# A change to a kernel

A Trainium2 kernel in raw Bass. Each change is traced through the code before it is run; then its result is given, and at the end why.

## The inputs

From the reference program:

~~~python
kernel_name = 'mk_vit_tower_d2_tok_img256_r4_8f6474'
~~~

The reference program's inputs, by name, type and shape:

~~~text
x: float32 [128, 1, 64, 1000]
L0_tok_weight: float32 [1600, 64]
L0_tok_bias: float32 [64]
L0_attn_Wq: float32 [64, 64]
L0_attn_Wk: float32 [64, 64]
L0_attn_Wv: float32 [64, 64]
L0_attn_Wo: float32 [64, 64]
L0_ffn_router_w1: float32 [64, 32]
L0_ffn_router_b1: float32 [32]
L0_ffn_router_w2: float32 [32, 6]
L0_ffn_router_b2: float32 [6]
L0_ffn_expert_w1: float32 [6, 64, 64]
L0_ffn_expert_b1: float32 [6, 64]
L0_ffn_expert_w2: float32 [6, 64, 64]
L0_ffn_expert_b2: float32 [6, 64]
L0_ffn_expert_w3: float32 [6, 64, 64]
L0_ffn_expert_b3: float32 [6, 64]
L1_attn_Wq_comp: float32 [64, 64]
L1_attn_Wkv_comp: float32 [64, 64]
L1_attn_Wqc: float32 [64, 48]
L1_attn_Wqr: float32 [64, 16]
L1_attn_Wkc: float32 [64, 48]
L1_attn_Wkr: float32 [64, 16]
L1_attn_Wv: float32 [64, 64]
L1_ffn_router_w: float32 [8, 64]
L1_ffn_w1: float32 [8, 64, 64]
L1_ffn_b1: float32 [8, 64]
L1_ffn_w2: float32 [8, 64, 64]
L1_ffn_b2: float32 [8, 64]
~~~

## The kernel

This version passes the check below. Parts that the changes do not touch are left out, as marked.

~~~python
from contextlib import ExitStack
import concourse.bass as bass
import numpy as np
from concourse import mybir
F32 = mybir.dt.float32
F32R = mybir.dt.float32r
BF16 = mybir.dt.bfloat16
ALU = mybir.AluOpType
ACT = mybir.ActivationFunctionType
AX_X = mybir.AxisListType.X
B = 128
R = 64
T = 1000
PW, SW = 25, 12
L = (T - PW) // SW + 1
D = 64
G = 8
NG = B // G
NPAIR = G // 2
HALF = NPAIR * L
E0, E1 = 6, 8
EP = 8
RH = 32
ROPE0 = 48
EPS = 1e-5
BIG = 1e30
CP = 32
NR = 3 * CP
UNIT = 16
NU = B // UNIT
# ... lines 31 to 36 stand in the diff
    count = np.maximum(l, 1).astype(np.float32)
    relu_mask = (l[:, None] <= l[None, :]).astype(np.float32) / count[None, :]
    causal_bias = np.where(l[None, :] <= l[:, None], 0.0, -BIG).astype(np.float32)
    half = (D - ROPE0) // 2
    theta = (np.float32(1.0) / np.power(np.float32(10000.0), np.arange(half, dtype=np.float32) / np.float32(half))).astype(np.float32)
    angle = (np.arange(L, dtype=np.float32)[:, None] * theta[None, :]).astype(np.float32)
    cos, sin = np.cos(angle).astype(np.float32), np.sin(angle).astype(np.float32)
    rope = np.zeros((2, 2, 2, D - ROPE0, L), np.float32)
    place = np.zeros((2, 2, 2, D - ROPE0, 2, D), np.float32)
    for r in range(D - ROPE0):
        rope[:, 0, :, r], rope[:, 1, :, r] = cos[:, r // 2], sin[:, r // 2]
        for s in (0, 1):
            place[:, 0, s, r, s, ROPE0 + r] = 1.0
            place[:, 1, s, r, s, ROPE0 + r + 1 - 2 * (r % 2)] = 1.0 - 2.0 * (r % 2)
    out = {
        "c_ident": np.eye(128, dtype=np.float32),
        "c_relu_mask": relu_mask,
# ... lines 54 to 69 left out
def in_groups(step, first=0):
    for g in range(first, NG):
        step(g)
def exists(g):
    return 0 <= g < NG
def wait(eng, sem, value):
    if value > 0:
        eng.wait_ge(sem, value)
# ... lines 78 to 80 left out
class Chain:
    def __init__(self, eng, sem):
        self.eng, self.sem, self.k = eng, sem, 0
# ... lines 84 to 86 left out
    def settle(self):
        if self.k:
            self.eng.wait_ge(self.sem, self.k)
# ... lines 90 to 94 left out
def slots(t, g):
    return t[:, g * G:g * G + G, :]
# ... lines 97 to 100 left out
def build(nc, A, out):
    with ExitStack() as ctx:
        def sb(name, shape, dt=F32):
            return ctx.enter_context(nc.sbuf_tensor(name, shape, dt))
        psum = ctx.enter_context(nc.psum_tensor("bank", [128, 8, 512], F32))
# ... lines 106 to 112 left out
        ident = sb("ident", [128, 128])
        ident16 = sb("ident16", [128, 128], BF16)
        def sem(name):
            return ctx.enter_context(nc.semaphore(name))
        attn = [relu_weights(nc, A, sb, sem, ident), rope_weights(nc, A, sb, sem, ident)]
# ... lines 118 to 123 left out
        with ExitStack() as inner:
            P = stage_patches(nc, A, inner, sem, banks, h, stats, ident, ident16, attn, moe, norm[0])
        Z = zeroed_tiles(sb, sem)
        R = stage_relu_attention(nc, ctx, sem, psum, h, stats, ident, attn, norm[0], norm[1], Z, P)
        with ExitStack() as inner:
            M = stage_moe(nc, inner, sem, psum, h, stats, ident, ident16, 0, moe[0], norm[1], norm[2], Z, R, None, moe[1])
            S = stage_rope_attention(nc, inner, sem, psum, h, stats, ident, attn[1], norm[2], norm[3], Z, M)
        with ExitStack() as inner:
            N = stage_moe(nc, inner, sem, psum, h, stats, ident, ident16, 1, moe[1], norm[3], None, Z, S, out, None)
        S.behind = N
        with nc.Block() as block:
            @block.sync
            def _(sp):
                P.sync(sp)
                N.sync(sp)
            @block.gpsimd
            def _(pool):
                for stage in (P, R, M, S, N):
                    stage.gpsimd(pool)
            @block.scalar
            def _(act):
                p, r, m, s, n = (stage.scalar(act) for stage in (P, R, M, S, N))
# ... lines 146 to 166 left out
            def _(pe):
                p, r, m, s, n = (stage.tensor(pe) for stage in (P, R, M, S, N))
# ... lines 169 to 208 left out
            def _(dve):
                p, r, m, s, n = (stage.vector(dve) for stage in (P, R, M, S, N))
# ... lines 211 to 234 left out
def zeroed_tiles(sb, sem):
    Z = Tiles()
    Z.v = [sb(f"v{p}", [128, NPAIR * 2 * D]) for p in range(4)]
    Z.pt = [sb(f"pt{p}", [128, G, L]) for p in (0, 1)]
    Z.cp = sb("cp", [L, 2 * G, 3, CP], BF16)
    Z.ct = [sb(f"ct{p}", [128, G, L], BF16) for p in (0, 1)]
    Z.rh = sb("rh", [2 * RH + 1, HALF])
    Z.pool_cleared, Z.dve_cleared = sem("z_pool_cleared"), sem("z_dve_cleared")
    return Z
def stage_patches(nc, A, stack, new_sem, banks, h, stats, ident, ident16, attn, moe, following):
    def sb(name, shape, dt=F32):
        return stack.enter_context(nc.sbuf_tensor(name, shape, dt))
    def sem(name):
        return new_sem(name)
    x = A["x"].rearrange("(k s) o r t -> (s o r) k t", s=2)
    image = [sb(f"image{p}", [128, NPAIR, T]) for p in range(3)]
    cols = [sb(f"cols{p}", [128, SW, UNIT // 2, NBLOCK]) for p in (0, 1)]
    weight = sb("tok_weight", [128, PW, D])
    bias = sb("tok_bias", [128, 1])
# ... lines 254 to 260 stand in the diff
    stored = sem("patches_stored")
    own = sem("patches_own")
    sum_bank = [banks[0:2], banks[2:4]]
    turn_bank = banks[4:6]
    w = A["L0_tok_weight"].rearrange("(r c) d -> r c d", c=PW)
    b1 = A["L0_tok_bias"].rearrange("(d a) -> d a", a=1)
    def sync(sp):
        def load(g):
            for q in (0, 1):
                sp.dma_start(image[g % 3][:, 2 * q:2 * q + 2, :], x[:, NPAIR * g + 2 * q:NPAIR * g + 2 * q + 2, :]).then_inc(loaded[g % 3][q], 16)
        for g in range(3):
            load(g)
        def step(g):
            if exists(g + 3):
                sp.wait_ge(parted, 2 * g + 2)
                load(g + 3)
        in_groups(step)
        for W in moe:
            W.load(sp)
    def gpsimd(pool):
        for W in (*attn, *moe):
            W.clear(pool)
        for f in range(AHEAD):
# ... lines 284 to 290 stand in the diff
        act.wait_ge(consts, 3 * 16)
        for u in range(NU):
            act.wait_ge(summed, u + 1)
            if u >= 2:
                act.wait_ge(turned, u - 1)
            for s in (0, 1):
                act.activation(fm[u % 2][s][:], sum_bank[u % 2][s][:, 0:HALF], ACT.Gelu, bias=bias[:]).then_inc(activated, 1)
            if u == 0:
                for W in attn:
                    W.load(act)
            yield
    def tensor(pe):
        pe.wait_ge(weights, 2 * 16)
        def turn(u):
            if u == 0:
                pe.wait_ge(consts, 3 * 16)
            if u >= 1:
                pe.wait_ge(stored, u)
            for s in (0, 1):
                pe.wait_ge(activated, 2 * u + 1 + s)
                for j in range(NPAIR):
                    mm = pe.transpose(turn_bank[s][0:L, 128 * j:128 * j + 128], fm[u % 2][s][:, L * j:L * j + L], ident[:])
            mm.then_inc(turned, 1)
        def window(u, c, s, t, j0, j1):
            m = c // SW
            return pe.matmul(sum_bank[u % 2][s][t * D:(t + 1) * D, L * j0:L * j1], weight[s * R:(s + 1) * R, c, :],
                             cols[u % 2][s * R:(s + 1) * R, c % SW, 2 * j0 + t:2 * j1:2, m:m + L],
# ... lines 318 to 329 stand in the diff
                    pe.wait_ge(activated, 2 * u - 2)
                for c in range(PW):
                    if u == NU - 1 and c == 9:
                        turn(u - 1)
                    if u == NU - 1 and c in (13, 18):
                        yield
                    for s in (0, 1):
                        for t in (0, 1):
                            mm = window(u, c, s, t, 0, NPAIR)
            mm.then_inc(summed, 1)
            if 1 <= u < NU - 1:
                turn(u - 1)
            if u in MULTIPLY_IN:
                k = MULTIPLY_IN.index(u)
                for i in (0, 1):
                    attn[i].multiply(pe, k, banks[6 + i])
            yield
        turn(NU - 1)
    def vector(dve):
        scale = following.scale(dve, 0)
        def part(g, q):
            u, k = g // 2, NPAIR * (g % 2) + 2 * q
            dve.wait_ge(loaded[g % 3][q], g // 3 * 16 + 16)
# ... lines 353 to 359 stand in the diff
            for s in (0, 1):
                ins = dve.tensor_copy(h[:, UNIT * u + s:UNIT * u + UNIT:2, :], turn_bank[s][0:L, :].rearrange("p (b d) -> p b d", d=D))
            ins.then_inc(stored, 1)
        def statistics(g):
            dve.wait_ge(stored, g // 2 + 1)
            for b in range(G):
                ins = dve.bn_stats(slot(stats, g, b), slot(h, g, b))
            ins.then_inc(following.counted, 1)
        for i in range(4):
            part(i // 2, i % 2)
        dve.wait_ge(consts, 3 * 16)
        dve.tensor_copy(ident16[:], ident[:]).then_inc(own, 1)
        for u in range(NU):
            if u + 1 < NU:
                for i in range(4):
                    part(2 * u + 2 + i // 2, i % 2)
            if u == NU - 2:
# ... lines 377 to 392 left out
    P = Tiles()
    P.sync, P.gpsimd, P.scalar, P.tensor, P.vector = sync, gpsimd, scalar, tensor, vector
    P.parted, P.activated, P.stored = parted, activated, stored
    return P
class LayerNorm:
# ... lines 398 to 413 left out
    def scale(self, dve, part):
        first, end = ((0,) + self.ends)[part:part + 2]
        cols = slice(G * first, G * end)
        even, odd = self.stats[:, cols, 1], self.stats[:, cols, 4]
        var, d, q = (self.tmp[:, i, cols] for i in range(3))
# ... lines 419 to 422 left out
        self.mark(dve.scalar_tensor_tensor(q, self.stats[:, cols, 2], EPS * D, self.stats[:, cols, 5], ALU.add, ALU.add))
        self.link(dve, dve.tensor_tensor(d, even, odd, ALU.subtract))
        yield
        self.mark(dve.scalar_tensor_tensor(self.mean[:, cols], d, -0.5, even, ALU.mult, ALU.add))
        self.link(dve, dve.scalar_tensor_tensor(var, d, float(n * n) / D / D, d, ALU.mult, ALU.mult))
        self.link(dve, dve.scalar_tensor_tensor(var, q, 1.0 / D, var, ALU.mult, ALU.add))
        yield
        self.link(dve, dve.tensor_scalar(d.bitcast(bits), var.bitcast(bits), 1, None, ALU.arith_shift_right))
        self.link(dve, dve.tensor_scalar(d.bitcast(bits), d.bitcast(bits), -1, 0x5F3759DF, ALU.mult, ALU.add))
# ... lines 432 to 435 left out
        self.link(dve, dve.scalar_tensor_tensor(q, q, -10.0 / 3, q, ALU.add, ALU.mult))
        self.link(dve, dve.scalar_tensor_tensor(d, q, 5.0, d, ALU.add, ALU.mult))
# ... lines 438 to 440 left out
        dve.scalar_tensor_tensor(self.rstd[:, cols], q, 1.5 * 0.375, d, ALU.add, ALU.mult).then_inc(self.scaled, 1)
# ... lines 442 to 447 left out
    def normalise(self, pool, g):
# ... lines 449 to 451 left out
        pool.tensor_tensor(self.centred[:], slots(self.h, g), mean.broadcast_to([L, G, D]), ALU.subtract).then_inc(self.shifted, 1)
        pool.wait_ge(self.shifted, g + 1)
        if self.halves:
            pool.tensor_tensor(self.rows(g).rearrange("p (j s) d -> p s j d", s=2), self.centred[:].rearrange("p (s j) d -> p s j d", s=2),
                               self.rstd[:, G * g:G * g + G].rearrange("p (s j) -> p s j", s=2).unsqueeze(3).broadcast_to([L, 2, NPAIR, D]),
# ... lines 457 to 459 left out
def relu_weights(nc, A, sb, sem, ident):
# ... lines 461 to 466 left out
    loaded, cleared, in_bank, placed = sem("ra_loaded"), sem("ra_cleared"), sem("ra_in_bank"), sem("ra_placed")
# ... lines 468 to 470 left out
    def load(eng):
        for i, n in enumerate(("L0_attn_Wq", "L0_attn_Wk", "L0_attn_Wv", "L0_attn_Wo")):
            eng.dma_start(raw[:, i, :], A[n]).then_inc(loaded, 16)
        eng.dma_start(W.mask[:], A["c_relu_mask"]).then_inc(loaded, 16)
    def multiply(pe, k, bank):
        if k == 0:
            pe.wait_ge(loaded, 5 * 16)
            for s in (0, 1):
                pe.matmul(bank[s * D:(s + 1) * D, s * D:(s + 1) * D], raw[:, 0, :], raw[:, 1, :], start=True, stop=True)
            pe.transpose(bank[0:D, 3 * D:4 * D], raw[:, 3, :], ident[0:D, 0:D]).then_inc(in_bank, 1)
        else:
            pe.wait_ge(placed, 3)
            for s in (0, 1):
                mm = pe.matmul(bank[s * D:(s + 1) * D, s * D:(s + 1) * D], raw[:, 2, :], wo_t[:], start=True, stop=True)
            mm.then_inc(in_bank, 1)
    def place(dve, k, bank):
        dve.wait_ge(cleared, 2)
        dve.wait_ge(in_bank, k + 1)
        for s in (0, 1):
            block = slice(s * D, (s + 1) * D)
            dve.tensor_copy((W.vo if k else W.qk)[block, block], bank[block, block]).then_inc(placed, 1)
        if k == 0:
            dve.tensor_copy(wo_t[:], bank[0:D, 3 * D:4 * D]).then_inc(placed, 1)
# ... lines 494 to 496 left out
def rope_weights(nc, A, sb, sem, ident):
# ... lines 498 to 505 left out
    loaded, cleared, in_bank, placed = sem("sa_loaded"), sem("sa_cleared"), sem("sa_in_bank"), sem("sa_placed")
    def clear(pool):
        pool.memset(W.w[:], 0.0).then_inc(cleared, 1)
    def load(eng):
        for i, n in enumerate(("L1_attn_Wq_comp", "L1_attn_Wkv_comp")):
            eng.dma_start(comp[:, i, :], A[n]).then_inc(loaded, 16)
        for i, n in enumerate(("L1_attn_Wqc", "L1_attn_Wkc")):
            eng.dma_start(heads[:, i, 0:ROPE0], A[n]).then_inc(loaded, 16)
        for i, n in enumerate(("L1_attn_Wqr", "L1_attn_Wkr")):
            eng.dma_start(heads[:, i, ROPE0:D], A[n]).then_inc(loaded, 16)
        eng.dma_start(heads[:, 2, :], A["L1_attn_Wv"]).then_inc(loaded, 16)
        eng.dma_start(W.rope[:], A["c_rope"]).then_inc(loaded, 16)
        eng.dma_start(W.place[:], A["c_place"]).then_inc(loaded, 16)
        eng.dma_start(W.bias[:], A["c_causal_bias"]).then_inc(loaded, 16)
    def multiply(pe, k, bank):
        if k == 0:
            pe.wait_ge(loaded, 10 * 16)
            for i in (0, 1):
                mm = pe.transpose(bank[0:D, D * i:D * i + D], comp[:, i, :], ident[0:D, 0:D])
            mm.then_inc(in_bank, 1)
        else:
            pe.wait_ge(placed, 1)
            for i in range(3):
                for s in (0, 1):
                    mm = pe.matmul(bank[s * D:(s + 1) * D, D * i:D * i + D], comp_t[:, min(i, 1), :], heads[:, i, :], start=True, stop=True)
            mm.then_inc(in_bank, 1)
    def place(dve, k, bank):
        dve.wait_ge(in_bank, k + 1)
        if k == 0:
            dve.tensor_copy(comp_t[:], bank[0:D, 0:2 * D].rearrange("p (i d) -> p i d", d=D)).then_inc(placed, 1)
            return
        dve.wait_ge(cleared, 1)
        for s in (0, 1):
            rows, cols = slice(s * D, (s + 1) * D), slice(s * D, (s + 1) * D)
            for i in (0, 1):
                dve.tensor_copy(W.w[rows, i, s * D:s * D + ROPE0], bank[rows, D * i:D * i + ROPE0]).then_inc(placed, 1)
                for a in (0, 1):
                    at = D * i + (2 * a + s) * (D - ROPE0)
                    dve.tensor_copy(W.w[rows, 2, at:at + D - ROPE0], bank[rows, D * i + ROPE0:D * i + D]).then_inc(placed, 1)
            dve.tensor_copy(W.w[rows, 3, cols], bank[rows, 2 * D:3 * D]).then_inc(placed, 1)
# ... lines 546 to 548 left out
def stage_relu_attention(nc, stack, new_sem, psum, h, stats, ident, weights, mine, following, Z, before):
    def sb(name, shape, dt=F32):
        return stack.enter_context(nc.sbuf_tensor(name, shape, dt))
    def sem(name):
        return new_sem("ra_" + name)
    xt = [sb(f"ra_xt{p}", [128, HALF]) for p in (0, 1)]
    q = [sb(f"ra_q{p}", [128, HALF]) for p in (0, 1)]
    W = weights[0]
# ... lines 557 to 569 left out
    added = sem("added")
    def gpsimd(pool):
        pool.wait_ge(before.parted, 4 * NU)
# ... lines 573 to 577 left out
        def step(f):
            wait(pool, x_turned, f - 2)
            mine.normalise(pool, f)
        for f in range(AHEAD, NG):
            step(f)
# ... lines 583 to 589 left out
    def scalar(act):
        def copy_x(g):
            act.wait_ge(x_turned, g + 1)
            act.activation(xt[g % 2][:], x_bank[:, 0:HALF], ACT.Copy).then_inc(x_ready, 1)
        def copy_qv(g):
            act.wait_ge(q_done, g + 1)
            wait(act, scored, g - 1)
            act.activation(q[g % 2][:], q_bank[:, 0:HALF], ACT.Copy).then_inc(q_ready, 1)
# ... lines 598 to 606 left out
        def step(g):
            if exists(g + 2):
                copy_x(g + 2)
            if exists(g + 1):
                copy_qv(g + 1)
        for g in range(NG):
            step(g)
            yield
    def tensor(pe):
        def turn(g):
# ... lines 617 to 620 left out
            for j in range(NPAIR):
                mm = pe.transpose(x_bank[:, L * j:L * j + L], mine.rows(g)[:, 2 * j:2 * j + 2, :], ident[0:L, 0:L])
            mm.then_inc(x_turned, 1)
        def project(g):
            if g == 0:
                for w in weights:
# ... lines 627 to 629 left out
            pe.matmul(q_bank[:, 0:HALF], W.qk[:], xt[g % 2][:], start=True, stop=True).then_inc(q_done, 1)
            wait(pe, v_ready, g)
            for j in range(NPAIR):
                mm = pe.matmul(v_bank[0:L, 128 * j:128 * j + 128], xt[g % 2][:, L * j:L * j + L], W.vo[:], start=True, stop=True)
            mm.then_inc(v_done, 1)
        def image(b):
            at = 128 * (b % NPAIR) + D * (b // NPAIR)
            return slice(at, at + D)
        def mix(g):
            pe.wait_ge(v_ready, g + 1)
            pe.wait_ge(weighed, g + 1)
            wait(pe, added, g - 1)
# ... lines 642 to 652 left out
        def score(g):
# ... lines 654 to 657 left out
            for j in range(NPAIR):
                at = slice(L * j, L * j + L)
                for s in (0, 1):
                    rows = slice(s * D, (s + 1) * D)
                    mm = pe.matmul(s_bank[:, NPAIR * s + j, :], xt[g % 2][rows, at], q[g % 2][rows, at], start=True, stop=True)
# ... lines 663 to 675 left out
    def vector(dve):
# ... lines 677 to 681 left out
        def add(g):
            dve.wait_ge(mixed, g + 1)
            dve.tensor_tensor(slots(h, g), o_bank[g % 2][0:L, :].rearrange("p (b d) -> p b d", d=D), slots(h, g), ALU.add).then_inc(added, 1)
        def statistics(g):
            dve.wait_ge(added, g + 1)
# ... lines 687 to 694 left out
        for g in range(NG):
# ... lines 696 to 699 left out
            if exists(g - 1):
                add(g - 1)
# ... lines 702 to 709 left out
        add(NG - 1)
    R = Tiles()
    R.gpsimd, R.scalar, R.tensor, R.vector = gpsimd, scalar, tensor, vector
    R.added = added
    return R
def stage_rope_attention(nc, stack, new_sem, psum, h, stats, ident, W, mine, following, Z, before):
    def sb(name, shape, dt=F32):
        return stack.enter_context(nc.sbuf_tensor(name, shape, dt))
    def sem(name):
        return new_sem("sa_" + name)
    w, rope, bias = W.w, W.rope, W.bias
    xt = [sb(f"sa_xt{p}", [128, HALF]) for p in (0, 1)]
    turned = sb("sa_turned", [128, NPAIR, L])
    qk = [sb(f"sa_qk{p}", [128, 2, HALF]) for p in (0, 1)]
# ... lines 724 to 732 left out
    qk_bank, p_bank = psum[:, 2:4, 0:HALF], psum[0:L, 4:6, 0:HALF]
# ... lines 734 to 754 left out
    added = sem("added")
    SCALE = float(D) ** -0.5
    S = Tiles()
    def gpsimd(pool):
        def step(f):
            wait(pool, x_turned, f - 2)
            mine.normalise(pool, f)
        in_groups(step, AHEAD)
# ... lines 763 to 765 left out
    def scalar(act):
        def copy_x(g):
            act.wait_ge(x_turned, g + 1)
            act.activation(xt[g % 2][:], xo_bank[:, 0:HALF], ACT.Copy).then_inc(x_ready, 1)
# ... lines 770 to 809 left out
    def tensor(pe):
        def turn(g):
# ... lines 812 to 814 left out
            for j in range(NPAIR):
                mm = pe.transpose(xo_bank[:, L * j:L * j + L], mine.rows(g)[:, 2 * j:2 * j + 2, :], ident[0:L, 0:L])
            mm.then_inc(x_turned, 1)
        def project(g):
            x = xt[g % 2][:]
# ... lines 820 to 824 left out
            pe.matmul(rv_bank[:, 0:HALF], w[:, 2, :], x, start=True, stop=True).then_inc(r_done, 1)
        def place(g):
            pe.wait_ge(r_turned, g + 1)
            for i in (0, 1):
                rows = slice(i * D, (i + 1) * D)
                mm = pe.matmul(qk_bank[:, i, :], W.place[rows, :], turned[rows].rearrange("p j l -> p (j l)"), start=False, stop=True)
            mm.then_inc(qk_done, 1)
        def project_v(g):
            pe.wait_ge(r_turned, g + 1)
            for j in range(NPAIR):
                mm = pe.matmul(rv_bank[0:L, 128 * j:128 * j + 128], xt[g % 2][:, L * j:L * j + L], w[:, 3, :], start=True, stop=True)
            mm.then_inc(v_done, 1)
        def score(g):
            pe.wait_ge(qk_ready, g + 1)
            wait(pe, biased, g)
            for j in range(NPAIR):
                at = slice(L * j, L * j + L)
                for s in (0, 1):
                    rows = slice(s * D, (s + 1) * D)
                    mm = pe.matmul(s_bank[:, NPAIR * s + j, :], qk[g % 2][rows, 0, at], qk[g % 2][rows, 1, at], start=True, stop=True)
            mm.then_inc(scored, 1)
        def turn_p(g):
            wait(pe, p_ready, g)
            pe.wait_ge(raised, G * g + G)
            if g == 0:
                pe.wait_ge(before.added, NG)
            for b in range(G):
                mm = pe.transpose(p_bank[:, b // NPAIR, L * (b % NPAIR):L * (b % NPAIR) + L], prob[g % 2][:, b, :], ident[0:L, 0:L])
            mm.then_inc(p_turned, 1)
        def image(b):
            at = 128 * (b % NPAIR) + D * (b // NPAIR)
            return slice(at, at + D)
# ... lines 857 to 901 left out
    def vector(dve):
        def rope_parts(g):
            dve.wait_ge(r_done, g + 1)
            wait(dve, qk_done, g)
            dve.tensor_tensor(turned[:], rv_bank[:, 0:HALF].rearrange("p (j l) -> p j l", l=L),
                              rope[:].unsqueeze(1).broadcast_to([128, NPAIR, L]), ALU.mult).then_inc(r_turned, 1)
        def mask(g):
            dve.wait_ge(scored, g + 1)
            wait(dve, raised, G * g - G)
            dve.tensor_tensor(masked[g % 2][:], s_bank, bias[:].unsqueeze(1).broadcast_to([L, G, L]), ALU.add).then_inc(biased, 1)
# ... lines 912 to 915 left out
        def add(g):
# ... lines 917 to 923 left out
            dve.tensor_tensor(slots(h, g), mixed_sb[:], slots(h, g), ALU.add).then_inc(added, 1)
# ... lines 925 to 928 left out
        def statistics(g):
            dve.wait_ge(added, g + 1)
# ... lines 931 to 937 left out
        for g in range(NG):
# ... lines 939 to 950 left out
            if exists(g - 1):
                add(g - 1)
# ... lines 953 to 961 left out
        add(NG - 1)
    S.gpsimd, S.scalar, S.tensor, S.vector = gpsimd, scalar, tensor, vector
    S.qk_ready, S.v_ready, S.biased, S.scaled, S.added = qk_ready, v_ready, biased, scaled, added
    return S
def moe_weights(nc, A, sb, sem, layer):
    last = layer == 1
    E = E1 if last else E0
# ... lines 969 to 990 left out
    W.loaded, W.cleared, W.prepared = sem(tag + "loaded"), sem(tag + "cleared"), sem(tag + "prepared")
# ... lines 992 to 997 left out
    def load(eng):
        def get(dst, src):
            W.n_loads += 1
            eng.dma_start(dst, src).then_inc(W.loaded, 16)
        w_in, b_in = A["L1_ffn_w1" if last else "L0_ffn_expert_w1"], A["L1_ffn_b1" if last else "L0_ffn_expert_b1"]
        w_out, b_out = A["L1_ffn_w2" if last else "L0_ffn_expert_w3"], A["L1_ffn_b2" if last else "L0_ffn_expert_b3"]
        eng.wait_ge(W.cleared, len(zeroed))
# ... lines 1005 to 1027 left out
    def prepare(dve):
# ... lines 1029 to 1034 left out
        dve.wait_ge(W.loaded, W.n_loads * 16)
        link(dve.tensor_copy(W.sel[:], W.sel_raw[:]))
        yield
        for j in range(3):
            src = W.bo_raw if j == 0 else W.bo_rest
            link(dve.tensor_copy(W.bo_part[:], src[:]))
            if j == 0:
                link(dve.tensor_scalar(W.bo_sum[:], W.bo_part[:], W.part[:, j:j + 1], None, ALU.mult))
            else:
                link(dve.scalar_tensor_tensor(W.bo_sum[:], W.bo_part[:], W.part[:, j:j + 1], W.bo_sum[:], ALU.mult, ALU.add))
            if j < 2:
                link(dve.tensor_tensor(W.bo_rest[:], src[:], W.bo_part[:], ALU.subtract))
# ... lines 1047 to 1051 left out
def stage_moe(nc, stack, new_sem, psum, h, stats, ident, ident16, layer, W, mine, following, Z, before, out, later):
    last = layer == 1
    E = E1 if last else E0
    NP = E // 2
    LAST = NP - 1
    FRONT = 4
# ... lines 1058 to 1075 left out
    def sem(name):
        return new_sem(f"m{layer}_{name}")
    xt = [sb(f"xt{p}", [128, HALF]) for p in range(FRONT + 2)]
    h1 = [sb(f"h1_{n}", [128, 2, HALF]) for n in range(RING)]
    h2 = None if last else [sb(f"h2_{n}", [128, 2, HALF]) for n in range(RING)]
    hm = [sb(f"hm{k}", [128, 2, HALF]) for k in range(NP)]
    osb = sb("osb", [128, HALF])
# ... lines 1083 to 1089 left out
    fin = [sb(f"fin{p}", [L, G, D]) for p in (0, 1)] if last else None
    if last:
        back, front, h1_bank, cb_bank = psum[:, 0, :], psum[:, 1, :], psum[:, 2:4, 0:HALF], psum[:, 6:8, 0:HALF]
        o_banks = [psum[:, 4, 0:HALF], psum[:, 5, 0:HALF]]
    else:
        h1_bank, cb_bank, h2_bank = psum[:, 0:2, 0:HALF], psum[:, 2:4, 0:HALF], psum[:, 6:8, 0:HALF]
        front = back = psum[:, 4, :]
# ... lines 1097 to 1099 left out
    def turn_bank(f):
        return psum[:, (0, 2, 3, 2, 0)[f], :] if last and f <= FRONT else front
# ... lines 1102 to 1105 left out
    r_ready = sem("r_ready")
    routed = sem("routed")
    lg_read = sem("lg_read")
    exp_a, exp_in, exp_b = sem("exp_a"), sem("exp_in"), sem("exp_b")
    cw_ready, rest_ready, rounded = sem("cw_ready"), sem("rest_ready"), sem("rounded")
    cp_ready = sem("cp_ready")
    c_turned = sem("c_turned")
    c_ready = sem("c_ready")
    h1_done, h1_ready = sem("h1_done"), sem("h1_ready")
    h2_done, h2_ready = sem("h2_done"), sem("h2_ready")
    cb_done = sem("cb_done")
    hm_ready = sem("hm_ready")
    o_pairs = sem("o_pairs")
    o_done = sem("o_done")
    o_even = sem("o_even")
    o_ready = sem("o_ready")
    o_turned = sem("o_turned")
# ... lines 1123 to 1137 stand in the diff
            if last and f > FRONT + 1:
                pool.wait_ge(hm_ready, NP * (f - FRONT - 2) + 1)
            mine.normalise(pool, f)
        in_groups(step, AHEAD)
        if following is not None:
            pool.wait_ge(normed, NG)
            for f in range(AHEAD):
                following.normalise(pool, f)
    def scalar(act):
        def copy_x(f):
            act.wait_ge(x_turned, f + 1)
            if last:
                wait(act, o_ready, f - FRONT - 1)
            else:
                wait(act, h1_done, (f - FRONT - 1) * NP)
            act.activation(xt[f % len(xt)][:], turn_bank(f)[:, 0:HALF], ACT.Copy).then_inc(x_ready, 1)
        def router_hidden(f):
# ... lines 1155 to 1158 left out
            act.activation(rh[0:2 * RH, :], front[0:2 * RH, 0:HALF], ACT.Relu, bias=W.br1[:]).then_inc(r_ready, 1)
# ... lines 1160 to 1176 left out
        def combine(g):
            act.wait_ge(c_turned, g + 1)
            wait(act, o_done, g - 1)
            act.activation(ct[g % 2][0:NR, :, :], back[0:NR, 0:G * L // 2].bitcast(BF16).rearrange("p (b l) -> p b l", l=L),
# ... lines 1181 to 1193 left out
        def output(g):
            act.wait_ge(o_done, g + 1)
            wait(act, o_turned, g)
            act.activation(osb[:], o_bank[:, 0:HALF], ACT.Copy).then_inc(o_ready, 1)
# ... lines 1198 to 1216 left out
        for g in range(NG):
            f = g + FRONT
            for k in range(NP):
# ... lines 1220 to 1229 left out
                if not last:
                    if k == 0:
                        if exists(f):
                            copy_x(f)
                        if exists(g - 1):
                            output(g - 1)
                        if exists(f):
                            router_hidden(f)
                    if (g % 2, k) == (1, 2) and exists(f):
                        exponents((g + 3) // 2)
                if (g % 2, k) == SECOND and exists(g + 2):
                    weight_of_second(g // 2 + 1)
                if k == COMBINE and exists(g + 1):
                    combine(g + 1)
                if last:
                    if k == 0 and g and exists(f):
# ... lines 1246 to 1252 stand in the diff
        def turn(f):
            pe.wait_ge(normed, f + 1)
            if last and f <= FRONT:
                if f in (0, FRONT):
                    pe.wait_ge(before.scaled, NG if f else NG - 4)
                elif f < 3:
                    pe.wait_ge(before.qk_ready, NG)
                else:
                    pe.wait_ge(x_ready, 2)
            elif last or f < FRONT:
                wait(pe, lg_read, f)
            else:
                pe.wait_ge(c_ready, f - FRONT + 1)
            for j in range(NPAIR):
                mm = pe.transpose(turn_bank(f)[:, L * j:L * j + L], mine.rows(f)[:, 2 * j:2 * j + 2, :], ident[0:L, 0:L])
            mm.then_inc(x_turned, 1)
        def router(f):
            pe.wait_ge(x_ready, f + 1)
            pe.matmul(front[0:2 * RH, 0:HALF], W.wr[:], xt[f % len(xt)][:], start=True, stop=True).then_inc(r_done, 1)
        def logits(f):
# ... lines 1273 to 1275 left out
            for j in range(NPAIR):
                o = front[0:L, 2 * EP * j:2 * EP * j + 2 * EP]
                if last:
                    mm = pe.matmul(o, xt[f % len(xt)][:, L * j:L * j + L], W.wr[:], start=True, stop=True)
# ... lines 1280 to 1282 left out
        def turn_combine(g):
            pe.wait_ge(cp_ready, g // 2 + 1)
            if g >= 2:
                pe.wait_ge(added, g - 1)
# ... lines 1287 to 1290 left out
            for b in range(G):
                mm = pe.transpose(back[0:NR, b * L // 2:(b + 1) * L // 2].bitcast(BF16),
                                  cp[:, G * (g % 2) + b].rearrange("p i c -> p (i c)"), ident16[0:L, 0:L])
            mm.then_inc(c_turned, 1)
        def layer1(g, k):
            n = g * NP + k
            wait(pe, h1_ready, n)
            for s in (0, 1):
                rows = slice(s * D, (s + 1) * D)
                for e in (0, 1):
                    mm = pe.matmul(h1_bank[e * D:(e + 1) * D, s, :], W.w1[rows, 2 * k + e, :], xt[g % len(xt)][rows, :], start=True, stop=True)
            mm.then_inc(h1_done, 1)
        def spread(g, k):
# ... lines 1304 to 1306 left out
            for s in (0, 1):
                rows = slice(s * D, (s + 1) * D)
# ... lines 1309 to 1312 left out
        def layer2(g, k):
# ... lines 1314 to 1316 left out
            for s in (0, 1):
                for e in (0, 1):
                    rows, at = slice(e * D, (e + 1) * D), (e + s) % 2
                    mm = pe.matmul(h2_bank[at * D:(at + 1) * D, s, :], W.w2[rows, k, :], h1[n % RING][rows, s, :], start=True, stop=True)
            mm.then_inc(h2_done, 1)
        def sum_pair(g, k):
            pe.wait_ge(hm_ready, g * NP + k + 1)
            if k == 0:
                wait(pe, o_ready, g)
                if g == 0 and not last:
                    pe.wait_ge(before.added, NG)
            for s in (0, 1):
                cols = slice(s * D, (s + 1) * D)
                if last:
                    for e in (0, 1):
                        rows = slice(e * D, (e + 1) * D)
                        mm = pe.matmul(o_banks[e][cols, :], W.wo[rows, 0, k, :], hm[k][rows, s, :], start=(k == 0), stop=False)
                else:
                    mm = pe.matmul(o_bank[cols, 0:HALF], W.wo[:, s, k, :], hm[k][:, s, :], start=(k == 0), stop=False)
            mm.then_inc(o_pairs, 1)
        def finish_sum(g):
            for s in (0, 1):
                cols = slice(s * D, (s + 1) * D)
                if last:
                    for e in (0, 1):
                        rows = slice(e * D, (e + 1) * D)
                        mm = pe.matmul(o_banks[e][cols, :], W.bo[rows, :], ct[g % 2][rows, s:G:2, :], start=False, stop=True)
                else:
                    mm = pe.matmul(o_bank[cols, 0:HALF], W.bo[0:NR, :], ct[g % 2][0:NR, s:G:2, :], start=False, stop=True)
            mm.then_inc(o_done, 1)
        def turn_output(g):
            pe.wait_ge(o_ready, g + 1)
            if not last and exists(g + 1 + FRONT):
                pe.wait_ge(lg_read, g + 2 + FRONT)
            else:
                pe.wait_ge(c_ready, min(g + 2, NG))
# ... lines 1353 to 1358 stand in the diff
        if last:
            turn(0)
            yield
            turn(1)
            yield
            pe.wait_ge(before.v_ready, NG)
            logits(0)
            yield
            turn(2)
            logits(1)
            yield
            logits(2)
            turn(3)
            yield
            logits(3)
            pe.wait_ge(x_ready, FRONT)
            layer1(0, 0)
            yield
# ... lines 1377 to 1387 left out
        def pair_before(g, k, step):
            if k:
                step(g, k - 1)
            elif exists(g - 1):
                step(g - 1, LAST)
        def step0(g):
            f = g + FRONT
            for k in range(NP):
# ... lines 1396 to 1400 left out
                if (g, k) == (0, 0):
                    pe.wait_ge(before.added, NG - 1)
# ... lines 1403 to 1455 left out
    def vector(dve):
# ... lines 1457 to 1460 left out
        def take_logits(f):
            dve.wait_ge(routed, f + 1)
            bank = front[0:L, 0:G * EP].rearrange("p (b e) -> p b e", e=EP)[:, :, 0:E]
            here = lg[f // 2 % 2][:, G * (f % 2):G * (f % 2) + G, :]
            if last:
                dve.tensor_copy(here, bank).then_inc(lg_read, 1)
                return
            ch(dve.tensor_reduce(top[:, f % 2, :], bank, AX_X, ALU.max))
            dve.tensor_tensor(here, bank, wide(top[:, f % 2, :], G), ALU.subtract).then_inc(lg_read, 1)
        def split(n, i):
            at = slice(i * EP, i * EP + E)
# ... lines 1472 to 1489 left out
        def route_last(n, r):
            src = lg[n % 2]
            second = small[:, 2, :]
            ch.settle()
            if r == 0:
                dve.wait_ge(lg_read, 2 * n + 2)
                ch(dve.tensor_reduce(small[:, 0, :], src[:], AX_X, ALU.max))
                ch.mark(dve.tensor_tensor(src[:], src[:], wide(small[:, 0, :]), ALU.subtract))
            if r == 1:
                ch.mark(dve.scalar_tensor_tensor(idx[:], src[:], 0.0, firsts, ALU.is_ge, ALU.mult))
            if r == 2:
# ... lines 1501 to 1503 left out
                ch(dve.scalar_tensor_tensor(rest[:], s1[:], -BIG, src[:], ALU.mult, ALU.add))
# ... lines 1505 to 1512 left out
            if r == 5:
                dve.wait_ge(exp_b, n + 1)
                ch.mark(dve.tensor_scalar(small[:, 6, :], small[:, 3, :], 0.5, 0.5, ALU.mult, ALU.add))
                ch(dve.tensor_scalar(small[:, 7, :], small[:, 3, :], -0.5, 0.5, ALU.mult, ALU.add))
                ch.mark(dve.tensor_tensor(s1[:], s1[:], wide(small[:, 6, :]), ALU.mult))
                ch(dve.tensor_tensor(s2[:], s2[:], wide(small[:, 7, :]), ALU.mult))
                dve.tensor_tensor(cw[:], s1[:], s2[:], ALU.add).then_inc(cw_ready, 1)
# ... lines 1520 to 1522 left out
        def route(n, k):
            second = small[:, 2, :]
            ch.settle()
            if k == 0:
                dve.wait_ge(lg_read, 2 * n + 2)
                dve.wait_ge(exp_a, n + 1)
                ch.mark(dve.tensor_reduce(small[:, 5, :], ev[:], AX_X, ALU.add))
# ... lines 1530 to 1532 left out
            if k == 1:
                ch.mark(dve.reciprocal(small[:, 6, :], small[:, 5, :]))
                ch(dve.scalar_tensor_tensor(rest[:], s1[:], -4.0, ev[:], ALU.mult, ALU.add))
                ch(dve.tensor_reduce(second, rest[:], AX_X, ALU.max))
                dve.scalar_tensor_tensor(small[:, 3, :], second, -1.0, small[:, 6, :], ALU.add, ALU.mult).then_inc(exp_in, 1)
# ... lines 1538 to 1542 left out
            if k == 3:
                dve.wait_ge(exp_b, n + 1)
                ch(dve.tensor_scalar(small[:, 5, :], small[:, 4, :], 1.0, None, ALU.add))
                ch(dve.reciprocal(small[:, 6, :], small[:, 5, :]))
                ch.mark(dve.tensor_tensor(small[:, 7, :], small[:, 4, :], small[:, 6, :], ALU.mult))
            if k == 4:
                ch.mark(dve.tensor_tensor(s1[:], s1[:], wide(small[:, 6, :]), ALU.mult))
                ch(dve.tensor_tensor(s2[:], s2[:], wide(small[:, 7, :]), ALU.mult))
                ch.mark(dve.tensor_tensor(cw[:], s1[:], s2[:], ALU.add))
            if k >= 5:
                split(n, k - 5)
        def weigh(g, k):
            n = g * NP + k
            dve.wait_ge(cb_done, n + 1)
            dve.wait_ge(h1_ready if last else h2_ready, n + 1)
            wait(dve, o_pairs, n + 1 - NP)
            src = h1 if last else h2
            dve.tensor_tensor(hm[k][:], cb_bank, src[n % RING][:], ALU.mult).then_inc(hm_ready, 1)
        def output(g):
            dve.wait_ge(o_done, g + 1)
            wait(dve, o_turned, g)
# ... lines 1564 to 1569 stand in the diff
                dve.wait_ge(sent[g % 2], g // 2 * 16)
            dst = fin[g % 2][:] if last else slots(h, g)
            dve.tensor_tensor(dst, back[0:L, :].rearrange("p (b d) -> p b d", d=D), slots(h, g), ALU.add).then_inc(added, 1)
        def statistics(g):
            dve.wait_ge(added, g + 1)
            for b in range(G):
                ins = dve.bn_stats(slot(stats, g, b), slot(h, g, b))
            ins.then_inc(following.counted, 1)
        def count(g):
            dve.wait_ge(before.added, g + 1)
            mine.count(dve, g)
        prepare = None if last else later.prepare(dve)
        scale_mine = [mine.scale(dve, part) for part in (1, 2)]
        scale_next = [] if last else [following.scale(dve, part) for part in (0, 1)]
        take_logits(0)
        yield
        take_logits(1)
# ... lines 1587 to 1618 left out
        def step(g):
            f = g + FRONT
            for k in range(NP):
                if k == 1 and last and exists(g - 1):
                    output(g - 1)
                if k == (2 if last else 1) and exists(f):
                    take_logits(f)
                if k == 3 and exists(g - 1) and last:
                    residual(g - 1)
                for r in (FIRST_ROUTE if g == 0 else ROUTE).get((g % 2, k), ()):
                    if exists(2 * pair_of(g, r)):
                        (route_last if last else route)(pair_of(g, r), r)
                if not last and g % 2 == 1 and k and exists(g - 4 + k):
                    statistics(g - 4 + k)
                if k == 1 and exists(g - 1) and not last:
                    residual(g - 1)
                if (g, k) in PREPARE:
                    go(prepare, 1)
                for part, pieces in enumerate(SCALE_MINE):
                    go(scale_mine[part], pieces.get((g, k), 0))
                for part, pieces in enumerate(SCALE_NEXT):
                    go(scale_next[part], pieces.get((g, k), 0))
                weigh(g, k)
                if (g, k) in COUNT:
# ... lines 1643 to 1653 stand in the diff
    return M
_INS = [
    "x", "L0_tok_weight", "L0_tok_bias", "L0_attn_Wq", "L0_attn_Wk", "L0_attn_Wv", "L0_attn_Wo",
    "L0_ffn_router_w1", "L0_ffn_router_b1", "L0_ffn_router_w2", "L0_ffn_router_b2",
    "L0_ffn_expert_w1", "L0_ffn_expert_b1", "L0_ffn_expert_w2", "L0_ffn_expert_b2", "L0_ffn_expert_w3", "L0_ffn_expert_b3",
    "L1_attn_Wq_comp", "L1_attn_Wkv_comp", "L1_attn_Wqc", "L1_attn_Wqr", "L1_attn_Wkc", "L1_attn_Wkr", "L1_attn_Wv",
    "L1_ffn_router_w", "L1_ffn_w1", "L1_ffn_b1", "L1_ffn_w2", "L1_ffn_b2",
]
def kernel(**inputs):
    import concourse.bacc as _bacc
    from concourse.bass_utils import run_bass_kernel_spmd as _run
    nc = _bacc.Bacc("TRN2", target_bir_lowering=False, num_devices=1)
    arrays, A = {}, {}
    for name in _INS:
        a = np.ascontiguousarray(inputs[name])
        arrays[f"in_{name}_dram"] = a
        A[name] = nc.dram_tensor(f"in_{name}_dram", a.shape, mybir.dt.from_np(a.dtype), kind="ExternalInput").ap()
# ... lines 1671 to 1677 left out
~~~

## The check

Each version is built for the chip and then run in the instruction-level simulator with its race detector on. The run must end, and the outputs must be finite and agree with the reference within bounds. A version can fail by a data race, a semaphore race, a deadlock, NaN or inf, wrong values, a read of memory that it has not written, or a refusal by the build. The simulator fills memory that was never written with NaN and refuses most reads of bytes that still belong to an earlier tile.

## Change 1, to the kernel above

~~~diff
--- before.py
+++ after.py
@@ -31,6 +31,7 @@
 NBLOCK = L + (PW - 1) // SW
 MULTIPLY_IN, SCALE_IN = (2, 3), (4, 5)
 RING = 3
+FIRST = 9
 AHEAD = 3
 def constants():
     l = np.arange(L)
@@ -254,7 +255,7 @@
     fm = [[sb(f"tok_fm{p}{s}", [128, HALF]) for s in (0, 1)] for p in (0, 1)]
     loaded = [[sem(f"image_loaded{p}{q}") for q in (0, 1)] for p in range(3)]
     weights, consts = sem("weights_loaded"), sem("consts_loaded")
-    parted = sem("image_parted")
+    parted, half_parted = sem("image_parted"), sem("image_half_parted")
     summed = sem("patches_summed")
     activated = sem("patches_activated")
     turned = sem("patches_turned")
@@ -284,7 +285,10 @@
             following.normalise(pool, f)
     def scalar(act):
         for s in (0, 1):
-            act.dma_start(weight[s * R:(s + 1) * R, :, :], w).then_inc(weights, 16)
+            act.dma_start(weight[s * R:(s + 1) * R, 0:FIRST, :], w[:, 0:FIRST, :]).then_inc(weights, 16)
+        act.wait_ge(loaded[0][0], 16)
+        for s in (0, 1):
+            act.dma_start(weight[s * R:(s + 1) * R, FIRST:PW, :], w[:, FIRST:PW, :]).then_inc(weights, 16)
         for s in (0, 1):
             act.dma_start(bias[s * D:(s + 1) * D, :], b1).then_inc(consts, 16)
         act.dma_start(ident[:], A["c_ident"]).then_inc(consts, 16)
@@ -318,12 +322,16 @@
                              start=(c == 0), stop=(c == PW - 1))
         for u in range(NU):
             if u == 0:
-                for j in (0, 2):
-                    pe.wait_ge(parted, j + 2)
+                for j0, j1 in ((0, 1), (1, NPAIR)):
+                    pe.wait_ge(parted if j0 else half_parted, NPAIR if j0 else 1)
                     for c in range(PW):
+                        if j0 == 0 and c == SW // 2:
+                            pe.wait_ge(parted, 1)
+                        if j0 == 0 and c == FIRST:
+                            pe.wait_ge(weights, 4 * 16)
                         for s in (0, 1):
                             for t in (0, 1):
-                                mm = window(u, c, s, t, j, j + 2)
+                                mm = window(u, c, s, t, j0, j1)
             else:
                 pe.wait_ge(parted, 4 * u + 4)
                 if u >= 2:
@@ -353,7 +361,12 @@
             if u >= 2:
                 dve.wait_ge(summed, u - 1)
             src, dst = image[g % 3][:, 2 * q:2 * q + 2, :], cols[u % 2][:, :, k:k + 2, :]
-            dve.tensor_copy(dst[:, :, :, 0:NBLOCK - 1], src[:, :, 0:(NBLOCK - 1) * SW].rearrange("p k (m c) -> p c k m", c=SW))
+            blocks = src[:, :, 0:(NBLOCK - 1) * SW].rearrange("p k (m c) -> p c k m", c=SW)
+            if g == 0 and q == 0:
+                dve.tensor_copy(dst[:, 0:SW // 2, :, 0:NBLOCK - 1], blocks[:, 0:SW // 2]).then_inc(half_parted, 1)
+                dve.tensor_copy(dst[:, SW // 2:SW, :, 0:NBLOCK - 1], blocks[:, SW // 2:SW])
+            else:
+                dve.tensor_copy(dst[:, :, :, 0:NBLOCK - 1], blocks)
             dve.tensor_copy(dst[:, 0, :, NBLOCK - 1:NBLOCK], src[:, :, (NBLOCK - 1) * SW:(NBLOCK - 1) * SW + 1]).then_inc(parted, 1)
         def store(u):
             dve.wait_ge(turned, u + 1)
@@ -1123,15 +1136,19 @@
     added = sem("added")
     chain = sem("chain")
     sent = [sem(f"sent{p}") for p in (0, 1)] if last else None
+    def store_half(eng, i):
+        b = G * (NG - 1) + NPAIR * i
+        eng.dma_start(out.rearrange("b l d -> l b d")[:, b:b + NPAIR, :], fin[1][:, NPAIR * i:NPAIR * (i + 1), :]).then_inc(sent[1], 16)
     def sync(sp):
         if last:
             dst = out.rearrange("b l d -> l b d")
-            def step(g):
+            for g in range(NG - 1):
                 sp.wait_ge(added, g + 1)
                 sp.dma_start(dst[:, G * g:G * g + G, :], fin[g % 2][:]).then_inc(sent[g % 2], 16)
-            in_groups(step)
+            sp.wait_ge(added, NG)
+            store_half(sp, 0)
             for p in (0, 1):
-                sp.wait_ge(sent[p], NG // 2 * 16)
+                sp.wait_ge(sent[p], (NG // 2 + p) * 16)
     def gpsimd(pool):
         def step(f):
             wait(pool, x_turned, f - 2)
@@ -1246,7 +1263,10 @@
                         copy_x(f)
                     if g % 2 and k < 3 and exists(g + 1):
                         round_part((g + 1) // 2, k)
-        if not last:
+        if last:
+            act.wait_ge(added, NG + 1)
+            store_half(act, 1)
+        else:
             yield
             output(NG - 1)
     def tensor(pe):
@@ -1353,6 +1373,9 @@
             if g == NG - 1:
                 pe.wait_ge(added, g)
             for j in range(NPAIR):
+                if last and g == NG - 1 and j == 2:
+                    mm.then_inc(o_turned, 1)
+                    pe.wait_ge(o_ready, NG + 1)
                 mm = pe.transpose(back[0:L, 128 * j:128 * j + 128], osb[:, L * j:L * j + L], ident[:])
             mm.then_inc(o_turned, 1)
         pe.wait_ge(prepared, W.n_prepared)
@@ -1564,6 +1587,19 @@
             dve.tensor_tensor(osb[:], o_banks[0], xt[g % len(xt)][:], ALU.add).then_inc(o_even, 1)
             dve.wait_ge(o_even, g + 1)
             dve.tensor_tensor(osb[:], o_banks[1], osb[:], ALU.add).then_inc(o_ready, 1)
+        def output_half(i):
+            g, cols = NG - 1, slice(i * HALF // 2, (i + 1) * HALF // 2)
+            dve.wait_ge(o_done, g + 1)
+            wait(dve, o_turned, g)
+            dve.tensor_tensor(osb[:, cols], o_banks[0][:, cols], xt[g % len(xt)][:, cols], ALU.add).then_inc(o_even, 1)
+            dve.wait_ge(o_even, g + 1 + i)
+            dve.tensor_tensor(osb[:, cols], o_banks[1][:, cols], osb[:, cols], ALU.add).then_inc(o_ready, 1)
+        def residual_half(i):
+            g, images = NG - 1, slice(NPAIR * i, NPAIR * (i + 1))
+            dve.wait_ge(o_turned, g + 1 + i)
+            dve.wait_ge(sent[1], g // 2 * 16)
+            dve.tensor_tensor(fin[1][:, images, :], back[0:L, 256 * i:256 * (i + 1)].rearrange("p (b d) -> p b d", d=D), slots(h, g)[:, images, :],
+                              ALU.add).then_inc(added, 1)
         def residual(g):
             dve.wait_ge(o_turned, g + 1)
             if last and g >= 2:
@@ -1643,11 +1679,14 @@
                     count(COUNT[g, k])
         in_groups(step)
         if last:
-            output(NG - 1)
+            for i in (0, 1):
+                output_half(i)
+            for i in (0, 1):
+                residual_half(i)
         else:
             statistics(NG - 2)
             yield
-        residual(NG - 1)
+            residual(NG - 1)
     M = Tiles()
     M.sync, M.gpsimd, M.scalar, M.tensor, M.vector = sync, gpsimd, scalar, tensor, vector
     M.added, M.x_ready = added, x_ready
~~~

### Trace

**1. The hunks in order.**
- `FIRST = 9` is a new constant.
- `half_parted` is a new semaphore in the patch stage.
- The scalar queue splits the weight load into four DMAs, all on `weights`. Between the pairs it waits for `loaded[0][0]`.
- `tensor`, u = 0: the passes become pairs (0,1) and (1,4), with waits on `half_parted`, `parted` and `weights`.
- `part`: the first copy splits at column 6.
- `stage_moe`, last layer: `store_half` is added and `sync` stores 15 groups plus one half. The scalar queue stores the other half, on `sent[1]`.
- `turn_output`, last group: increments `o_turned` after j = 1 and waits for `o_ready` 17.
- `output_half` and `residual_half` are added on `osb`, `o_banks`, `back` and `fin[1]`.
- The tail of `vector` calls them instead of `output` and `residual`.

**2. Constants.** L = 975//12 + 1 = 82, HALF = 328, NBLOCK = 82 + 2 = 84, NG = 16, NU = 8, NPAIR = 4.

**3. Does the split copy cover what the early windows read?** `dst[:, 0:SW // 2, :, 0:NBLOCK - 1]` fills columns 0 to 5, images k = 0 and 1, blocks 0 to 82, then increments `half_parted`. Pair 0 reads `2 * j0 + t:2 * j1:2`, so k = t. For c = 0 to 5, m = 0, blocks 0 to 81 are read, all written.
At c = 6 PE waits for `parted` 1. That increment sits on the tail copy, behind the columns 6 to 11 copy on the same engine. The Trainium skill's VectorE page says the next op does not start until the pipe empties, but warns about visibility without a semaphore. The tail copy is a later compute instruction on the same engine and carries the increment, so PE's wait for it covers the earlier copy too. At c = 24, m = 2, block 83 of column 0 is read, written by the tail copy that made `parted` 1. The slice order p, c, k, m agrees on both sides.

**4. The second pass.** `parted` 4 means parts (0,0), (0,1), (1,0), (1,1), so k = 0 to 7. Pairs 1 to 3 read k = 2 to 7. That closes on `pe.wait_ge(parted if j0 else half_parted, NPAIR if j0 else 1)`.

**5. Accumulation bits.** Pair 0 finishes c = 0 to 24 on bank columns 0 to 81 before pair 1's `start=(c == 0)` clears bits over the same bank and quadrants. Only bits clear, the data stays, and pair 0 adds nothing afterwards. The two s go to separate banks and the two t to separate quadrants. Sound.

**6. The weight semaphore.** The writers, in issue order on the scalar queue, are D1 (s = 0, columns 0 to 8), D2 (s = 1, columns 0 to 8), `act.wait_ge(loaded[0][0], 16)`, D3 (s = 0, columns 9 to 24) and D4 (s = 1). Each adds 16 to `weights`. PE first does `pe.wait_ge(weights, 2 * 16)` and reads `weight[s * R:(s + 1) * R, c, :]` from c = 0.
Does 32 mean D1 and D2 have landed? The wait between the pairs is on the image load from the sync queue, which says nothing about D1 or D2. D3 and D4 can therefore be in flight with D2. Then D1's 16 plus D3's 16 is 32 with D2 unfinished, as is any mixture of partial increments.
The skill's DMA page states that completion is not FIFO per issuing engine, and that two in-flight DMAs sharing one semaphore let a wait pass early on the later one's increments. No other wait on PE covers D2: `half_parted` depends on the image only. Matmuls for s = 1 could then read bytes still being written. The old version had only two DMAs on `weights`, so 32 was the total. This is a wait that different increments can meet.
The later wait `weights` 64 at c = 9 is the full total, and is sound.

**7. Does the early wait deadlock?** `loaded[0][0]` reaches 16 from `load(0)`, which waits on nothing. It later reaches 32 only after `parted`, so the value 16 is met by one DMA. No cycle.

**8. Counts at the tail.** `o_even`, `o_ready` and `o_turned` stand at 15 after groups 0 to 14. `output_half(0)` makes `o_even` 16 and waits 16; half 1 makes it 17 and waits 17. `o_ready` becomes 16, then 17. `cols` is 0 to 163, then 164 to 327, that is pairs 0 to 1, then 2 to 3. Transposes j = 0 and 1 need `o_ready` 16; j = 2 waits 17. `o_turned` becomes 16, then 17, matching `g + 1 + i`. Each vector instruction takes one PSUM input.

**9. Does PE write `back` while VectorE reads it?** `back` is `psum[:, 0, :]`, a single bank. `residual_half(0)` waits for `o_turned` 16, given after j = 1, and reads `back[0:L, 0:256]`. PE, released by `o_ready` 17, writes `back[0:L, 256:512]` with j = 2 and 3. Both happen after `output_half(1)`; neither waits for the other.
The columns are disjoint, but the PSUM page counts a TensorE write and a VectorE read of one bank and quadrant at once as a collision, disjoint columns included. Partitions 0 to 81 share quadrants 0 to 2. This is a second fault, and it comes at the end of the run.

**10. Stores.** `sent[1]` gets groups 1, 3, ..., 13, which is 7 × 16 = 112, and `residual_half` waits 7 × 16. Only after half 0 is `added` 16, so the half-0 store cannot fill that count. The two final halves give 144 = (8 + 1) × 16, the total. `sent[0]` gets 8 × 16. `act.wait_ge(added, NG + 1)` waits for 17, which half 1 supplies. `fin[1]` halves are images 0 to 3 and 4 to 7, matching b = 120 and 124. Closed.

**11. Weighing.** Two unordered places remain. The wait of 32 on `weights` is met at the start of the run, with four increments able to fill it; the bank 0 overlap is met only in the last group. Some doubt stays over whether a checker takes DMAs of one queue as completing in order and compares PSUM by bytes. The forecast is a semaphore race on `weights`, with the bank conflict as the next candidate.

Verdict before the run: it fails with a semaphore race (chance of passing: 27 in 100).

### Result

The version failed with a semaphore race.

~~~text
SemaphoreRace: PE (I-2015) waits for semaphore $140 weights_loaded >= 32, which can be met by Activation (I-603) (incremented it to 16), Activation (I-604) (incremented it to 32) and also by Activation (I-606) (incremented it to 48), Activation (I-607) (incremented it to 64): on hardware the wait may pass after either.
~~~

## Trying a fix

Step 6 found it: PE's `weights` >= 32, meant for I-603 and I-604, can also count I-606 and I-607. The scalar queue must itself see 32 before issuing the second pair. Step 9's bank 0 collision is mended too: the last two transposes go to `front`.

~~~diff
--- before.py
+++ after.py
@@ -288,4 +288,5 @@
             act.dma_start(weight[s * R:(s + 1) * R, 0:FIRST, :], w[:, 0:FIRST, :]).then_inc(weights, 16)
         act.wait_ge(loaded[0][0], 16)
+        act.wait_ge(weights, 2 * 16)
         for s in (0, 1):
             act.dma_start(weight[s * R:(s + 1) * R, FIRST:PW, :], w[:, FIRST:PW, :]).then_inc(weights, 16)
@@ -1377,5 +1378,6 @@
                     mm.then_inc(o_turned, 1)
                     pe.wait_ge(o_ready, NG + 1)
-                mm = pe.transpose(back[0:L, 128 * j:128 * j + 128], osb[:, L * j:L * j + L], ident[:])
+                bank = front if last and g == NG - 1 and j >= 2 else back
+                mm = pe.transpose(bank[0:L, 128 * j:128 * j + 128], osb[:, L * j:L * j + L], ident[:])
             mm.then_inc(o_turned, 1)
         pe.wait_ge(prepared, W.n_prepared)
@@ -1599,5 +1601,5 @@
             dve.wait_ge(o_turned, g + 1 + i)
             dve.wait_ge(sent[1], g // 2 * 16)
-            dve.tensor_tensor(fin[1][:, images, :], back[0:L, 256 * i:256 * (i + 1)].rearrange("p (b d) -> p b d", d=D), slots(h, g)[:, images, :],
+            dve.tensor_tensor(fin[1][:, images, :], (back, front)[i][0:L, 256 * i:256 * (i + 1)].rearrange("p (b d) -> p b d", d=D), slots(h, g)[:, images, :],
                               ALU.add).then_inc(added, 1)
         def residual(g):
~~~

The second pair's increments now follow the two that PE's wait for 32 counts, so nothing else can meet it; 64 stays the total. The first pair waits on nothing, so no cycle arises, and no semaphore is added. The new risk is `front`: its last logits were likely read several groups earlier, and `o_ready` 17 orders PE behind the vector engine. Left-out users of that bank remain a small doubt. Chance of passing: 83 in 100.

The patched version passed the check.

The pass confirms the cure of the race; it was not run on a chip. The added wait orders more than needed: the second weight pair, and the loads behind it, now start after the first pair has landed. "must itself see 32" is too strong, since a semaphore for the second pair alone would do. No run tested the `front` hunks alone; they rest partly on left-out lines.

## Why change 1 failed

The deciding rule is in the Trainium skill's DMA page: completion is not FIFO per issuing engine, and DMAs in flight that share a semaphore can let a wait pass early. Before the change PE's first wait asked for the whole total of `weights`, which protected it. On a chip the fault could show as stale weights: the same page reports stale reads from such sharing on trn2.

The trace in hindsight. The forecast was right. Step 6 decided it: it saw that the image wait does not cover the first weight pair. One example in it is loose: D2 and D3 each spread 64 rows over the same 16 engines, and an engine's increment lands after that engine's earlier writes, so D3's whole 16 does not come before D2's data. The mixture of partial increments is the hazard: one engine may still be on D2 while others have already counted D3. The result settles step 11's doubt about DMAs of one queue: the checker does not take them as completing in order. The message does not mention step 9's bank conflict. By the PSUM page it is a real hazard in the failing version. In the patched version, for j >= 2 the last group's transposes go to `front`, another bank, and `residual_half(1)` reads there. Whether the checker would have reported the conflict was not run.

To carry over. When one DMA load is split into an early and a later part on one semaphore, check for every wait below the new total that the later part's increments are ordered after that wait, or after the increments that it counts; a semaphore of its own for the later part also does. A wait on some other load between the parts does not by itself order them.
